# A change to a kernel

A Trainium2 kernel in raw Bass. Each change is traced through the code before it is run; then its result is given, and at the end why.

## The inputs

From the reference program:

~~~python
kernel_name = 'mk_adj_resnorm_d4_adj_r2_ca4e2f'
~~~

The reference program's inputs, by name, type and shape:

~~~text
x: float32 [1354, 256]
adj: float32 [1354, 1354]
L0_gnn_weight: float32 [256, 256]
L1_gnn_W_sa: float32 [256, 256]
L1_gnn_a_sa: float32 [1, 512]
L1_gnn_W_gcnb: float32 [256, 256]
L1_gnn_b_gcnb: float32 [256]
L1_gnn_Wa: float32 [1, 512]
L1_gnn_ba: float32 [1]
L1_gnn_Wb: float32 [1, 512]
L1_gnn_bb: float32 [1]
L2_gnn_W: float32 [256, 256]
L2_gnn_b: float32 [256]
L3_gnn_W_stack: float32 [2, 256, 512]
~~~

## The kernel

This version passes the check below. Parts that the changes do not touch are left out, as marked.

~~~python
from contextlib import ExitStack
import concourse.bass as bass
from concourse import mybir
F32 = mybir.dt.float32
BF16 = mybir.dt.bfloat16
F32R = mybir.dt.float32r
ALU = mybir.AluOpType
ACT = mybir.ActivationFunctionType
AX = mybir.AxisListType
P = 128
BANK = 512
LN_EPS = 1e-5
ATTN_EPS = 1e-5
SLOPE = 0.01
# ... lines 15 to 17 left out
        self.sem = sem
class Own:
    def __init__(self, eng, sem):
        self.eng, self.sem, self.n = eng, sem, 0
# ... lines 22 to 25 left out
    def link(self, ins):
        self.eng.wait_ge(self.sem, self.mark(ins))
def gnn_stack(nc, x, adj, w0, w_sa, a_sa, w_gcn, b_gcn, wa, ba, wb, bb, w2, b2, w3, out):
    N, D = x.shape
    T = -(-N // P)
    FULL = N // P
    TAIL = N - FULL * P
    NP = T * P
    KD = D // P
    assert D == 2 * P and T - FULL == 1 and w3.shape[0] == 2
    CH = [(c, min(c + BANK, N)) for c in range(0, N, BANK)]
    NC = len(CH)
    EB = BANK // P
    BANKS_T = -(-T // EB)
    RING = 4
# ... lines 41 to 51 stand in the diff
        return g * EB, min(g * EB + EB, T)
    ctx = ExitStack()
    with ctx:
# ... lines 55 to 57 left out
        def sem(name):
            return Count(ctx.enter_context(nc.semaphore(name)))
        adjT = sb("adjT", [P, T, NP])
        x_all = sb("x_all", [P, T, D])
        xs = sb("xs", [P, 2, D])
        vbuf = sb("vbuf", [P, 4, D])
        ident = sb("ident", [P, P])
        identb = sb("identb", [P, P], BF16)
        ones = sb("ones", [P, P])
# ... lines 67 to 76 left out
        es = early("es", 8 * BANK, [P, 2, BANK])
        W2 = sb("W2", [P, KD, D])
        W2_base = nc.sbuf_base - KD * D * 4
        W3 = sb("W3", [P, 2, KD, 2 * D])
# ... lines 81 to 102 left out
        rden = sb("rden", [P, G, EB])
# ... lines 104 to 107 left out
        LONG = NP * 4
        SLOT = T * D * 4
        FEAT = -(-T * 2 * (D + 2) * 4 // 32) * 32
        at_e, at_z = 0, FEAT
        at_h, at_x, at_p = at_z + SLOT, at_z + 2 * SLOT, at_z + 3 * SLOT
        at_n = at_p + SLOT
        at_s = at_n + LONG
        at_m = at_s + LONG
# ... lines 116 to 120 left out
        def at(name, offset, shape, dt=F32):
            return nc.alloc_sbuf_tensor_at(name, shape, dt, offset=base + offset)
# ... lines 123 to 139 left out
        rows2 = at("rows2", at_h, [P, 2, NP])
        hT = at("hT", at_h, [P, KD, NP])
        cT = at("cT", at_h, [P, KD, NP])
        xb = at("xb", at_x, [P, T, D])
        xp5 = at("xp5", at_p, [P, T, D])
        nslb = at("nslb", at_n, [P, NP])
        esumb = at("esumb", at_s, [P, NP])
        mask_at = [at_m + b * LONG for b in range(3)] + [at_n, at_g, at_s]
        maskT = [at(f"maskT{b}", o, [P, NP], F32R) for b, o in enumerate(mask_at)]
        signs = at("signs", at_g, [P, 2, NP], BF16)
        M3 = at("M3", at_w, [P, 2, KD, D])
        W3T = at("W3T", at_e + 3 * LONG + 8 * D, [P, 2, KD, D])
# ... lines 152 to 161 stand in the diff
        def bankb(b):
            return psum[:, b, :].bitcast(BF16)
        adj_in = [sem("adj_in_0"), sem("adj_in_1"), sem("adj_in_2")]
# ... lines 165 to 178 left out
        class Norm:
            def __init__(s, n):
                s.var_ready, s.rstd_ready, s.x_ready = sem(n + "_var_ready"), sem(n + "_rstd_ready"), sem(n + "_x_ready")
        NA, NB, NM = Norm("binary"), Norm("attn"), Norm("mean")
# ... lines 183 to 196 left out
        class Ready:
            xT_ready, proj_ready = sem("mean_xT_ready"), sem("mean_proj_ready")
        C = Ready
        q_done, qT_ready, s_done, st_ready, rm_step = sem("q_done"), sem("qT_ready"), sem("s_done"), sem("st_ready"), sem("rm_step")
        max_turned, negmax_ready, dgm_ready, max_ready = (
# ... lines 202 to 207 stand in the diff
        NG = Norm("gat")
        block = ctx.enter_context(nc.Block())
        def chunk(g):
# ... lines 211 to 217 stand in the diff
        def tiles_to(g):
            return sum(len(tiles(n)) for n in range(g))
        @block.sync
        def _(sp):
# ... lines 222 to 226 left out
            for g in range(BANKS_T):
                t0, t1 = grp(g)
                t1 = min(t1, FULL)
                sp.dma_start(x_all[:, t0:t1, :], x[t0 * P:t1 * P, :].rearrange("(t p) d -> p t d", p=P)).then_inc(x_in[g].sem, 16)
            sp.wait_ge(pads_zero.sem, 1)
            sp.dma_start(x_all[0:64, FULL, :], x[FULL * P:FULL * P + 64, :]).then_inc(x_in[BANKS_T - 1].sem, 16)
            sp.dma_start(x_all[64:TAIL, FULL, :], x[FULL * P + 64:N, :]).then_inc(x_in[BANKS_T - 1].sem, 16)
# ... lines 234 to 238 left out
            sp.dma_start(adj_rows[64:TAIL, b, 0:N], adj[FULL * P + 64:N, :]).then_inc(adj_in_tail.sem, 16)
            sp.dma_start(W2[:, :, :], w2.rearrange("(k p) n -> p k n", p=P)).then_inc(late_in.sem, 16)
            for l in range(2):
                sp.dma_start(W3[:, l, :, :], w3[l].rearrange("(k p) n -> p k n", p=P)).then_inc(late_in.sem, 16)
# ... lines 243 to 259 left out
        def _(pool):
            nc.gpsimd.memset(ident[:, :], 0.0).then_inc(pool_chain.sem, 1)
# ... lines 262 to 281 left out
            def rsqrt(nm, i):
                r = kk(i)
                pool.wait_ge(nm.var_ready.sem, i + 1)
                nc.gpsimd.tensor_tensor(rstd[0:r, i % 4, :], veps[0:r, i % 4, :], nhalf[0:r, :], ALU.pow)\
                    .then_inc(nm.rstd_ready.sem, 1)
            for i in range(T):
                rsqrt(NA, i)
            for i in range(T):
                r = kk(i)
                pool.wait_ge(NA.x_ready.sem, T)
                nc.gpsimd.tensor_scalar(xp5[0:r, i, :], x_all[0:r, i, :], 0.5, 1.0, ALU.add, ALU.mult).then_inc(xp5_ready.sem, 1)
# ... lines 293 to 306 left out
            def add_bias2(i):
                r = kk(i)
                pool.wait_ge(b2_scaled.sem, i + 1)
                nc.gpsimd.tensor_tensor(bias2[0:r, i, :], bias2[0:r, i, :], x_all[0:r, i, :], ALU.add).then_inc(xb2_ready.sem, 1)
# ... lines 311 to 316 left out
            def add_probs(g, j):
# ... lines 318 to 320 left out
                if j == 0:
                    if g >= 2:
                        pool.wait_ge(gat_den.sem, g - 1)
                    nc.gpsimd.tensor_copy(e, buf(g)[:, 0, 0:w]).then_inc(es_added.sem, 1)
                else:
                    pool.wait_ge(es_added.sem, g * T + j)
                    nc.gpsimd.tensor_tensor(es[0:r, g % 2, 0:w], es[0:r, g % 2, 0:w], buf(g)[0:r, j, 0:w], ALU.add)\
                        .then_inc(es_added.sem, 1)
            for g in range(G - 2):
                for j in range(T):
# ... lines 331 to 345 stand in the diff
            own = Own(act, act_own.sem)
            act.dma_start(w0n[:, :, :], w0.rearrange("(k p) d -> p k d", p=P)).then_inc(w0_in.sem, 16)
            def adj_evac(i):
                if i >= PARTS:
                    act.wait_ge(agga_done.sem, i - PARTS + 1)
                for g in range(BANKS_T):
                    k0, k1 = grp(g)
                    act.wait_ge(adjT_turned.sem, i * BANKS_T + g + 1)
                    src = bank((i % 2) * BANKS_T + g, 0, (k1 - k0) * P).rearrange("p (k n) -> p k n", n=P)
                    nc.scalar.activation(adjT[:, k0:k1, i * P:(i + 1) * P], src, ACT.Copy)
                    nc.scalar.activation(hi[:, i % PARTS, k0:k1, :], src, ACT.Copy).then_inc(adjT_banks_read.sem, 1)
# ... lines 357 to 360 left out
            nc.scalar.activation(w0T[:, :, :], bankb(7)[:, 0:KD * D].rearrange("p (k n) -> p k n", k=KD),
                                 ACT.Copy).then_inc(w0T_ready.sem, 1)
            for g in range(BANKS_T):
                t0, t1 = grp(g)
                act.wait_ge(pos_ps.sem, g + 1)
                nc.scalar.activation(posT[:, :, t0 * P:t1 * P],
                                     bankb(3 + g).rearrange("p (k n) -> p k n", k=KD)[:, :, 0:(t1 - t0) * P],
                                     ACT.Copy).then_inc(posT_ready.sem, 1)
            for i in range(1, T):
                adj_evac(i)
            def degree(n, rows, src, dst):
                act.wait_ge(act_own.sem, own.mark(nc.scalar.activation(signs[0:rows, n % 2, 0:N], src, ACT.Sign)))
# ... lines 373 to 421 left out
            def w3T_evac(l):
                if l == 1:
                    act.wait_ge(m3_ps.sem, 1)
                for half in range(2):
                    act.wait_ge(w3_turned.sem, 2 * l + half + 1)
                    nc.scalar.activation(W3T[:, half, :, :], bank(half).rearrange("p (k n) -> p k n", k=KD),
                                         ACT.Copy).then_inc(w3T_ready.sem, 1)
            def m3_evac(l):
                act.wait_ge(m3_ps.sem, l + 1)
                nc.scalar.activation(M3[:, l, :, :], bank(2).rearrange("p (k n) -> p k n", k=KD),
                                     ACT.Copy).then_inc(m3_ready.sem, 1)
            def gate(i):
                r = kk(i)
                act.wait_ge(gate_in.sem, i + 1)
                nc.scalar.activation(vbuf[0:r, i % 4, :], vbuf[0:r, i % 4, :], ACT.Tanh, scale=0.5).then_inc(gate_ready.sem, 1)
            def high_half(i):
                r = kk(i)
                act.wait_ge(NB.x_ready.sem, i + 1)
                nc.scalar.activation(xhl[0:r, i, 0, :], x_all[0:r, i, :], ACT.Copy).then_inc(xh_ready.sem, 1)
            def scale_b2(i):
# ... lines 442 to 445 left out
                nc.scalar.activation(bias2[0:r, i, :], b2b[0:r, :], ACT.Copy, scale=brow[0:r, i:i + 1]).then_inc(b2_scaled.sem, 1)
# ... lines 447 to 457 left out
            for c, (c0, c1) in enumerate(CH):
                for m in range(KD):
                    act.wait_ge(c_done.sem, c * KD + m + 1)
                    nc.scalar.activation(cT[:, m, c0:c1], bank(c * KD + m, 0, c1 - c0), ACT.Copy).then_inc(cT_ready.sem, 1)
            def xT_evac(i):
                r = kk(i)
                act.wait_ge(c_turned.sem, i + 1)
                nc.scalar.activation(xT[0][:, :, i * P:i * P + r], bank(2 + i % 2, 0, KD * P)
                                     .rearrange("p (k n) -> p k n", k=KD)[:, :, 0:r], ACT.Copy).then_inc(C.xT_ready.sem, 1)
            def wh_evac(i):
                r = kk(i)
                act.wait_ge(wh_done.sem, i + 1)
                nc.scalar.activation(Wh[0][0:r, i, :], psum[0:r, 5, 0:D], ACT.Copy).then_inc(C.proj_ready.sem, 1)
            def q_evac(g):
# ... lines 472 to 484 stand in the diff
                if g >= 1:
                    act.wait_ge(max_ready.sem, g)
                for n, i in enumerate(tiles(g)):
                    r = kk(i)
                    nc.scalar.activation(dg[0:r, n, :], ident[0:r, :], ACT.Copy, scale=negmax[0:r, n:n + 1]).then_inc(dgm_ready.sem, 1)
            def exp_probs(g, j):
                r, w = kk(j), chunk(g)[2]
                act.wait_ge(sub_done.sem, g * T + j + 1)
                nc.scalar.activation(buf(g)[0:r, j, 0:w], buf(g)[0:r, j, 0:w], ACT.Exp).then_inc(prob_ready.sem, 1)
# ... lines 494 to 500 stand in the diff
                    act.wait_ge(rden_spread.sem, g)
                for n, i in enumerate(tiles(g)):
                    r = kk(i)
                    nc.scalar.activation(dgd[0:r, n, :], ident[0:r, :], ACT.Copy, scale=rden[0:r, g, n:n + 1]).then_inc(dgd_ready.sem, 1)
            def rdb_evac(g):
                w = chunk(g)[2]
                act.wait_ge(rden_spread.sem, g + 1)
                if g >= 1:
                    act.wait_ge(gat_read.sem, g)
# ... lines 510 to 517 stand in the diff
                if s >= 1:
                    wh_evac(s - 1)
                if s == 6:
                    q_evac(0)
                if s >= 7:
                    st_copy(0, s - 7)
# ... lines 524 to 608 stand in the diff
            own.link(nc.vector.memset(x_all[:, FULL, :], 0.0))
            nc.vector.memset(adj_rows[:, :, N:NP], 0.0).then_inc(pads_zero.sem, 1)
            nc.vector.memset(rdeg[:, :], 0.0)
            nc.vector.memset(attraw[:, :, :], 0.0)
            nc.vector.memset(xdot[:, :, :], 0.0)
            own.link(nc.vector.memset(Ub[:, :, :, :], 0.0))
            dve.wait_ge(w0_in.sem, 16)
            own.link(nc.vector.tensor_scalar(w0neg[:, :, :], w0n[:, :, :], 0.0, None, ALU.is_lt))
# ... lines 617 to 626 left out
            def positive(g):
                t0, t1 = grp(g)
                dve.wait_ge(x_in[g].sem, 48 if g == BANKS_T - 1 else 16)
                nc.vector.tensor_scalar(pos[:, t0:t1, :], x_all[:, t0:t1, :], 0.0, None, ALU.is_gt).then_inc(pos_ready.sem, 1)
# ... lines 631 to 651 left out
            def norm_stats(nm, i, v):
                r = kk(i)
                own.link(nc.vector.bn_stats(stats[0:r, i % 4, :], v))
                nc.vector.memset(idle[:, :], 0.0)
                own.link(nc.vector.bn_aggr(mv[0:r, i % 4, :], stats[0:r, i % 4, :]))
                nc.vector.tensor_scalar(veps[0:r, i % 4, :], mv[0:r, i % 4, 1:2], LN_EPS, None, ALU.add).then_inc(nm.var_ready.sem, 1)
# ... lines 658 to 797 left out
            def run_max(g, j):
                r, w, n = kk(j), chunk(g)[2], g * T + j
                m, src = rm[0:r, g % 2, 0:w], psum[0:r, SB[n % 3], 0:w]
                dve.wait_ge(s_done.sem, n + 1)
                if j == 0:
                    if g >= 2:
                        dve.wait_ge(max_turned.sem, g - 1)
                    nc.vector.tensor_copy(m, src).then_inc(rm_step.sem, 1)
                else:
                    dve.wait_ge(rm_step.sem, n)
                    nc.vector.tensor_tensor(m, src, m, ALU.max).then_inc(rm_step.sem, 1)
            def max_reduce(g):
                dve.wait_ge(max_turned.sem, g + 1)
                if g >= 1:
                    dve.wait_ge(dgm_ready.sem, tiles_to(g))
                whole = [i for i in tiles(g) if kk(i) == P]
                last = nc.vector.tensor_reduce(negmax[:, 0:len(whole)], bank(6, 0, len(whole) * P).rearrange("p (t n) -> p t n", n=P),
                                               AX.X, ALU.max, negate=True)
                if len(whole) < len(tiles(g)):
                    n = len(whole)
                    last = nc.vector.tensor_reduce(negmax[0:TAIL, n:n + 1], psum[0:TAIL, 6, n * P:(n + 1) * P], AX.X, ALU.max, negate=True)
                last.then_inc(negmax_ready.sem, 1)
            def soft_step(g, j):
                c0, c1, w = chunk(g)
                if j < T:
                    r = kk(j)
                    if j == 0:
                        dve.wait_ge(max_ready.sem, g + 1)
                    dve.wait_ge(st_ready.sem, g * T + j + 1)
                    nc.vector.tensor_tensor(buf(g)[0:r, j, 0:w], buf(g)[0:r, j, 0:w], psum[0:r, 7, 0:w], ALU.add).then_inc(sub_done.sem, 1)
                if j >= 2:
                    r = kk(j - 2)
                    dve.wait_ge(es_added.sem, g * T + j - 1)
                    nc.vector.tensor_tensor(buf(g)[0:r, j - 2, 0:w], buf(g)[0:r, j - 2, 0:w], adjT[0:r, j - 2, c0:c1], ALU.mult)\
                        .then_inc(pt_ready.sem, 1)
            def rden_cols(g):
# ... lines 834 to 866 stand in the diff
            def finish_out(i):
                r = kk(i)
                if i >= 2:
                    dve.wait_ge(out_done[i % 2].sem, 16 * (i // 2))
                dve.wait_ge(NG.rstd_ready.sem, i + 1)
                nc.vector.tensor_scalar(xs[0:r, i % 2, :], vbuf[0:r, i % 4, :], mv[0:r, i % 4, 0:1], rstd[0:r, i % 4, :], ALU.subtract,
# ... lines 873 to 950 stand in the diff
            pe.wait_ge(ident_ready.sem, 2)
            def adj_turn(i):
# ... lines 953 to 1038 left out
            def spread_left(c):
                c0, c1 = CH[c]
# ... lines 1041 to 1160 left out
            def c_proj(i):
                r = kk(i)
                pe.wait_ge(cT_ready.sem, KD * ((i * P) // BANK + 1))
                if i == 0:
                    pe.wait_ge(gate_in.sem, T)
                if i >= 2:
                    pe.wait_ge(NM.var_ready.sem, i - 1)
# ... lines 1168 to 1171 left out
            def turn_mean(i):
                r = kk(i)
                pe.wait_ge(NM.x_ready.sem, i + 1)
                if i >= 2:
                    pe.wait_ge(C.xT_ready.sem, i - 1)
                if i == 0:
                    pe.wait_ge(cT_ready.sem, NC * KD)
# ... lines 1179 to 1181 left out
            def wh_mean(i):
                r = kk(i)
                pe.wait_ge(C.xT_ready.sem, i + 1)
                if i >= 1:
                    pe.wait_ge(C.proj_ready.sem, i)
                for k in range(KD):
                    last = nc.tensor.matmul(psum[0:r, 5, 0:D], xT[0][:, k, i * P:i * P + r], W3[:, 0, k, 0:D],
                                            start=(k == 0), stop=(k == KD - 1))
                last.then_inc(wh_done.sem, 1)
            def q_mul(g):
                l = g // NC
                c0, c1, w = chunk(g)
                if l == 0:
                    pe.wait_ge(C.xT_ready.sem, tiles(g)[-1] + 1)
                else:
                    pe.wait_ge(xT1_ready.sem, g - NC + 1)
# ... lines 1198 to 1214 stand in the diff
                l, r, n = g // NC, kk(j), g * T + j
                c0, c1, w = chunk(g)
                if j == 0:
                    pe.wait_ge(qT_ready.sem, KD * (g + 1))
                if l == 0:
                    pe.wait_ge(C.xT_ready.sem, j + 1)
                else:
# ... lines 1222 to 1227 stand in the diff
                last.then_inc(s_done.sem, 1)
            def max_turn(g):
# ... lines 1230 to 1238 stand in the diff
                last.then_inc(max_turned.sem, 1)
# ... lines 1240 to 1245 stand in the diff
                    r = kk(i)
                    pe.wait_ge(dgm_ready.sem, tiles_to(g) + n + 1)
                    last = nc.tensor.matmul(bank(7, n * P, n * P + r), ones[0:r, :], dg[0:r, n, 0:r], start=True, stop=True)
                last.then_inc(max_ready.sem, 1)
            def sum_t(g, j):
                r, w = kk(j), chunk(g)[2]
                pe.wait_ge(pt_ready.sem, g * T + j + 1)
                if j == 0:
                    if g >= 1:
# ... lines 1255 to 1280 stand in the diff
                    last = nc.tensor.matmul(bank(6, n * P, n * P + r), ones[0:r, :], dgd[0:r, n, 0:r], start=True, stop=True)
                last.then_inc(rden_spread.sem, 1)
            def wh1(i):
                r = kk(i)
                pe.wait_ge(xT1_ready.sem, (i * P) // BANK + 1)
# ... lines 1286 to 1318 stand in the diff
                if s < T:
                    turn_mean(s)
                if s + 4 < T:
# ... lines 1322 to 1324 left out
                if s == 6:
                    q_mul(0)
                if s >= 7:
                    s_tile(0, s - 7)
# ... lines 1329 to 1403 stand in the diff
    import numpy as _np
    import concourse.bacc as _bacc
    from concourse import mybir as _mybir
# ... lines 1407 to 1417 left out
~~~

## The check

Each version is built for the chip and then run in the instruction-level simulator with its race detector on. The run must end, and the outputs must be finite and agree with the reference within bounds. A version can fail by a data race, a semaphore race, a deadlock, NaN or inf, wrong values, a read of memory that it has not written, or a refusal by the build. The simulator fills memory that was never written with NaN and refuses most reads of bytes that still belong to an earlier tile. The race detector takes semaphore waits and drains, with what follows from them, as order. Queue order serves between TensorE's matmuls and transposes, except in the row-tile case below; on another engine it does not order a compute instruction's write after an earlier compute instruction's read, whatever the distance. It also counts as data races, when nothing orders them, two engines on one PSUM bank and 32-partition quadrant, reads included; two matmuls from different row tiles of one tiling mode into one bank and quadrant; and two Pool instructions in which different Q7 cores both read or both write the same 16 partitions, the cores being counted from each operand's start partition. A wait on an engine's compute instruction covers its earlier compute instructions. Most reads of SBUF or PSUM bytes last written under another tensor's name are refused, padding included.

## Change 1, to the kernel above

~~~diff
--- before.py
+++ after.py
@@ -41,11 +41,13 @@
     MASKS = 6
     PARTS = 3
     XW = [6, 7, 3, 4, 5, 6]
-    LATE = {2: 2, 5: 3, 8: 4}
-    RM2 = [0, 0, 0, 0, 2, 1, 2, 2, 1, 1, 1]
-    QB = [0, 5, 2, 5, 5, 5]
+    QB = [(0, 1), (2, 3), (5, 0), (0, 1), (0, 1), (2, 3)]
     SB = [0, 1, 4]
     G = 2 * NC
+    LEAD_S = 4
+    CROSS = 2 * EB
+    WB = [5, 7, 5, 7, 5, 7, 5, 7, 5, 6, 5]
+    YB = [5, 5, 5, 5, 5, 2, 5, 2]
     def kk(k):
         return P if k < FULL else TAIL
     def grp(g):
@@ -152,10 +154,11 @@
         Wh = [at("Wh0", 0, [P, T, D]), at("Wh1", at_h, [P, T, D])]
         xT = [at("xT0", SLOT, [P, KD, NP]), at("xT1", at_z, [P, KD, NP])]
         QT = at("QT", at_x, [P, KD, NP])
-        ST = [at("ST0", at_p, [P, T, BANK]), at("ST1", at_m, [P, T, BANK]), at("ST2", 0, [P, T, BANK])]
+        ST = [at("ST0", at_p, [P, T, BANK]), at("ST1", at_m, [P, T, BANK])]
         rdb = nc.alloc_sbuf_tensor_at("rdb", [P, BANK], F32, offset=dots_base)
         dgd = nc.alloc_sbuf_tensor_at("dgd", [P, EB, P], F32, offset=W2_base)
-        x1n = at("x1n", at_x, [P, T, D])
+        x1n = at("x1n", 0, [P, T - CROSS, D])
+        tmp2 = at("tmp2", 4 * D * EB, [P, KD, BANK])
         psum = ctx.enter_context(nc.psum_tensor("psum", [P, 8, BANK], F32))
         def bank(b, lo_=0, hi_=BANK):
             return psum[:, b, lo_:hi_]
@@ -202,6 +205,7 @@
             sem("max_turned"), sem("negmax_ready"), sem("dgm_ready"), sem("max_ready"))
         sub_done, prob_ready, es_added, pt_ready = sem("sub_done"), sem("prob_ready"), sem("es_added"), sem("pt_ready")
         sum_done, gat_den, gat_read, xT1_ready = sem("sum_done"), sem("gat_den"), sem("gat_read"), sem("xT1_ready")
+        yT_ready, y_turned, y_read = sem("yT_ready"), sem("y_turned"), sem("y_read")
         rden_ready, dgd_ready, rden_spread, rdb_ready = sem("rden_ready"), sem("dgd_ready"), sem("rden_spread"), sem("rdb_ready")
         wh1_done, wh1_ready, x1_turned, x1n_ready, out_ready = (
             sem("wh1_done"), sem("wh1_ready"), sem("x1_turned"), sem("x1n_ready"), sem("out_ready"))
@@ -211,7 +215,7 @@
             c0, c1 = CH[g % NC]
             return c0, c1, c1 - c0
         def buf(g):
-            return ST[2] if g == G - 1 else ST[g % 2]
+            return ST[g % 2]
         def tiles(g):
             c0, c1, _ = chunk(g)
             return range(c0 // P, -(-c1 // P))
@@ -331,15 +335,13 @@
                     add_probs(g, j)
             for j in range(T):
                 add_probs(G - 2, j)
-                if j == 6:
-                    rsqrt(NG, 0)
-                if j == 9:
-                    rsqrt(NG, 1)
+                if 6 <= j < 6 + EB:
+                    rsqrt(NG, j - 6)
             for j in range(T):
                 add_probs(G - 1, j)
-                if j in LATE:
-                    rsqrt(NG, LATE[j])
-            for i in range(2 + len(LATE), T):
+                if 5 <= j < 5 + EB:
+                    rsqrt(NG, EB + j - 5)
+            for i in range(CROSS, T):
                 rsqrt(NG, i)
         @block.scalar
         def _(act):
@@ -472,13 +474,13 @@
                 c0, c1, w = chunk(g)
                 for m in range(KD):
                     act.wait_ge(q_done.sem, g * KD + m + 1)
-                    nc.scalar.activation(QT[:, m, c0:c1], bank(QB[g] + m, 0, w), ACT.Copy).then_inc(qT_ready.sem, 1)
+                    nc.scalar.activation(QT[:, m, c0:c1], bank(QB[g][m], 0, w), ACT.Copy).then_inc(qT_ready.sem, 1)
             def st_copy(g, j):
                 r, w = kk(j), chunk(g)[2]
                 n = g * T + j
                 act.wait_ge(rm_step.sem, n + 1)
                 if j == 0 and g >= 2:
-                    act.wait_ge(sum_done.sem, min(g - 1, NC))
+                    act.wait_ge(sum_done.sem, g - 1)
                 nc.scalar.activation(buf(g)[0:r, j, 0:w], psum[0:r, SB[n % 3], 0:w], ACT.Copy).then_inc(st_ready.sem, 1)
             def max_diag(g):
                 act.wait_ge(negmax_ready.sem, g + 1)
@@ -494,7 +496,7 @@
             def wh1_evac(i):
                 r = kk(i)
                 act.wait_ge(wh1_done.sem, i + 1)
-                nc.scalar.activation(Wh[1][0:r, i, :], psum[0:r, 2 + i % 2, 0:D], ACT.Copy).then_inc(wh1_ready.sem, 1)
+                nc.scalar.activation(Wh[1][0:r, i, :], psum[0:r, WB[i], 0:D], ACT.Copy).then_inc(wh1_ready.sem, 1)
             def den_diag(g):
                 act.wait_ge(rden_ready.sem, g + 1)
                 if g >= 1:
@@ -510,8 +512,11 @@
                 nc.scalar.activation(rdb[:, 0:w], bank(6, 0, w), ACT.Copy).then_inc(rdb_ready.sem, 1)
             def x1_copy(i):
                 r = kk(i)
-                act.wait_ge(x1_turned.sem, i + 1)
-                nc.scalar.activation(x1n[0:r, i, :], psum[0:r, i % 2, 0:D], ACT.Copy).then_inc(x1n_ready.sem, 1)
+                act.wait_ge(x1_turned.sem, i - CROSS + 1)
+                if i == CROSS:
+                    act.wait_ge(sum_done.sem, NC)
+                nc.scalar.activation(x1n[0:r, i - CROSS, :], psum[0:r, 5, 0:D], ACT.Copy)\
+                    .then_inc(x1n_ready.sem, 1)
             for s in range(T + 1):
                 if s < T:
                     xT_evac(s)
@@ -524,85 +529,61 @@
             for j in range(T - 6, T):
                 st_copy(0, j)
             q_evac(1)
+            max_diag(0)
             q_evac(2)
-            for j in range(3):
-                st_copy(1, j)
-            max_diag(0)
-            st_copy(1, 3)
-            st_copy(1, 4)
-            for j in range(T):
-                exp_probs(0, j)
-                if j + 5 < T:
-                    st_copy(1, j + 5)
-            max_diag(1)
-            for j in range(4):
-                exp_probs(1, j)
-            den_diag(0)
-            n = 0
-            for j in range(4, T):
-                exp_probs(1, j)
-                if j == 6:
-                    rdb_evac(0)
-                for _ in range(RM2[j]):
-                    st_copy(2, n)
-                    n += 1
-            while n < T:
-                st_copy(2, n)
-                n += 1
+            def both(g, s):
+                st_copy(g + 1, s)
+                exp_probs(g, s)
+            for g in (0, 1):
+                for s in range(T):
+                    both(g, s)
+                    if g == 1 and s == 0:
+                        den_diag(0)
+                    if g == 1 and s == 2:
+                        rdb_evac(0)
+                max_diag(g + 1)
             q_evac(3)
-            max_diag(2)
-            for j in range(T):
-                exp_probs(2, j)
-            den_diag(1)
-            st_copy(3, 0)
-            st_copy(3, 1)
-            rdb_evac(1)
-            st_copy(3, 2)
-            st_copy(3, 3)
+            for s in range(CROSS):
+                both(2, s)
+                if s == 0:
+                    den_diag(1)
+                if s == 2:
+                    rdb_evac(1)
+            for s in range(CROSS, T):
+                exp_probs(2, s)
             den_diag(2)
-            st_copy(3, 4)
-            st_copy(3, 5)
+            q_evac(4)
+            for i in range(2):
+                wh1_evac(i)
             rdb_evac(2)
-            for j in range(6, T):
+            for i in range(2, 4):
+                wh1_evac(i)
+            for j in range(CROSS, T):
                 st_copy(3, j)
-            for i in range(4):
+            for i in range(4, 6):
                 wh1_evac(i)
+            q_evac(5)
             max_diag(3)
-            for i in range(4, T):
+            for i in range(6, T):
                 wh1_evac(i)
-            for j in range(7):
-                exp_probs(3, j)
-            q_evac(4)
-            for j in range(7, T):
-                exp_probs(3, j)
-                st_copy(4, j - 7)
-            for j in range(T - 7, T):
-                st_copy(4, j)
-            q_evac(5)
-            for j in range(4):
-                st_copy(5, j)
+            for s in range(T):
+                both(3, s)
+                if s >= CROSS:
+                    x1_copy(s)
             max_diag(4)
-            for j in range(4, 7):
-                st_copy(5, j)
-            for j in range(T):
-                if j + 7 < T:
-                    st_copy(5, j + 7)
-                exp_probs(4, j)
-                if j == 4:
-                    x1_copy(0)
-                    x1_copy(1)
-                if j == 8:
-                    x1_copy(2)
-            x1_copy(3)
+            for s in range(T):
+                both(4, s)
+                if s == 0:
+                    den_diag(3)
+                if s == 2:
+                    rdb_evac(3)
             max_diag(5)
             for j in range(T):
                 exp_probs(5, j)
-                if j == 4:
-                    x1_copy(4)
-                if j == 7:
-                    x1_copy(5)
-            for i in range(6, T):
-                x1_copy(i)
+                if j == 0:
+                    den_diag(4)
+                if j == 2:
+                    rdb_evac(4)
         @block.vector
         def _(dve):
             own = Own(dve, dve_own.sem)
@@ -834,33 +815,41 @@
                 dve.wait_ge(gat_den.sem, g + 1)
                 whole = [n for n in tiles(g) if kk(n) == P]
                 n = len(whole)
-                last = nc.vector.reciprocal(rden[:, g, 0:n], bank(5, 0, n))
+                last = nc.vector.reciprocal(rden[:, g, 0:n], bank(6, 0, n))
                 if n < len(tiles(g)):
-                    last = nc.vector.reciprocal(rden[0:TAIL, g, n:n + 1], psum[0:TAIL, 5, n:n + 1])
+                    last = nc.vector.reciprocal(rden[0:TAIL, g, n:n + 1], psum[0:TAIL, 6, n:n + 1])
                 last.then_inc(rden_ready.sem, 1)
             def finish_t(g):
+                l = g // NC
                 c0, c1, w = chunk(g)
-                t = vbuf[:, :, :].rearrange("p (k a) n -> p k (a n)", k=KD)[:, :, 0:w]
+                t = (tmp2[:, :, :] if l else vbuf[:, :, :].rearrange("p (k a) n -> p k (a n)", k=KD))[:, :, 0:w]
                 dve.wait_ge(rdb_ready.sem, g + 1)
                 dve.wait_ge(sum_done.sem, g + 1)
                 nc.vector.tensor_tensor(t, psum[:, 2:4, 0:w], rdb[:, 0:w].unsqueeze(1).to_broadcast([P, KD, w]), ALU.mult)\
                     .then_inc(gat_read.sem, 1)
                 dve.wait_ge(gat_read.sem, g + 1)
-                own.link(nc.vector.tensor_tensor(t, t, xT[0][:, :, c0:c1], ALU.add))
-                nc.vector.scalar_tensor_tensor(out=xT[1][:, :, c0:c1], in0=t, scalar=SLOPE, in1=t, op0=ALU.mult, op1=ALU.max)\
-                    .then_inc(xT1_ready.sem, 1)
+                own.link(nc.vector.tensor_tensor(t, t, xT[l][:, :, c0:c1], ALU.add))
+                if l:
+                    nc.vector.scalar_tensor_tensor(out=QT[:, :, c0:c1], in0=t, scalar=SLOPE, in1=t, op0=ALU.mult, op1=ALU.max)\
+                        .then_inc(yT_ready.sem, 1)
+                else:
+                    nc.vector.scalar_tensor_tensor(out=xT[1][:, :, c0:c1], in0=t, scalar=SLOPE, in1=t, op0=ALU.mult, op1=ALU.max)\
+                        .then_inc(xT1_ready.sem, 1)
+            def finish_y(i):
+                r = kk(i)
+                v = vbuf[0:r, i % 4, :]
+                dve.wait_ge(y_turned.sem, i + 1)
+                nc.vector.tensor_tensor(v, psum[0:r, YB[i], 0:D], x_all[0:r, i, :], ALU.add)\
+                    .then_inc(y_read.sem, 1)
+                dve.wait_ge(y_read.sem, i + 1)
+                norm_stats(NG, i, v)
             def finish_n(i):
-                r, g = kk(i), NC + (i * P) // BANK
+                r, n = kk(i), i - CROSS
                 v = vbuf[0:r, i % 4, :]
-                if i == tiles(g)[0]:
-                    rden_cols(g)
-                    dve.wait_ge(rden_ready.sem, g + 1)
-                dve.wait_ge(x1n_ready.sem, i + 1)
-                dve.wait_ge(sum_done.sem, NC + i + 1)
-                n = i - tiles(g)[0]
-                nc.vector.scalar_tensor_tensor(out=v, in0=psum[0:r, 2 + i % 2, 0:D], scalar=rden[0:r, g, n:n + 1],
-                                               in1=x1n[0:r, i, :], op0=ALU.mult, op1=ALU.add).then_inc(gat_read.sem, 1)
-                dve.wait_ge(gat_read.sem, NC + i + 1)
+                dve.wait_ge(x1n_ready.sem, n + 1)
+                dve.wait_ge(sum_done.sem, G + n)
+                own.link(nc.vector.scalar_tensor_tensor(out=v, in0=psum[0:r, SB[n], 0:D], scalar=rden[0:r, G - 1, n:n + 1],
+                                                        in1=x1n[0:r, n, :], op0=ALU.mult, op1=ALU.add))
                 own.link(nc.vector.scalar_tensor_tensor(out=v, in0=v, scalar=SLOPE, in1=v, op0=ALU.mult, op1=ALU.max))
                 own.link(nc.vector.tensor_tensor(v, v, x_all[0:r, i, :], ALU.add))
                 norm_stats(NG, i, v)
@@ -873,78 +862,62 @@
                                         ALU.mult).then_inc(out_ready.sem, 1)
             for j in range(T):
                 run_max(0, j)
-            for j in range(3):
-                run_max(1, j)
             max_reduce(0)
-            run_max(1, 3)
-            run_max(1, 4)
-            for j in range(T + 2):
-                soft_step(0, j)
-                if j + 5 < T:
-                    run_max(1, j + 5)
-            max_reduce(1)
-            for j in range(4):
-                soft_step(1, j)
-            rden_cols(0)
-            n = 0
-            for j in range(4, T + 2):
-                soft_step(1, j)
-                if j == 6:
-                    finish_t(0)
-                for _ in range(RM2[j] if j < T else 0):
-                    run_max(2, n)
-                    n += 1
-            while n < T:
-                run_max(2, n)
-                n += 1
-            max_reduce(2)
-            for j in range(T + 2):
-                soft_step(2, j)
-            rden_cols(1)
-            run_max(3, 0)
-            run_max(3, 1)
-            finish_t(1)
-            run_max(3, 2)
-            run_max(3, 3)
+            def both(g, s):
+                if s < T:
+                    run_max(g + 1, s)
+                soft_step(g, s)
+            for g in (0, 1):
+                for s in range(T + 2):
+                    both(g, s)
+                    if g == 1 and s == 0:
+                        rden_cols(0)
+                    if g == 1 and s == 2:
+                        finish_t(0)
+                max_reduce(g + 1)
+            for s in range(CROSS):
+                both(2, s)
+                if s == 0:
+                    rden_cols(1)
+                if s == 2:
+                    finish_t(1)
+            for s in range(CROSS, T + 2):
+                soft_step(2, s)
             rden_cols(2)
-            run_max(3, 4)
-            run_max(3, 5)
             finish_t(2)
-            for j in range(6, T):
+            for j in range(CROSS, T):
                 run_max(3, j)
             max_reduce(3)
-            for j in range(T + 2):
-                soft_step(3, j)
-                if j >= 7 and j < T:
-                    run_max(4, j - 7)
-            for j in range(T - 7, T):
-                run_max(4, j)
-            for j in range(4):
-                run_max(5, j)
+            for s in range(T + 2):
+                both(3, s)
             max_reduce(4)
-            for j in range(4, 7):
-                run_max(5, j)
-            for j in range(T + 2):
-                if j + 7 < T:
-                    run_max(5, j + 7)
-                soft_step(4, j)
-                if j == 6:
-                    finish_n(0)
-                if j == 7:
-                    finish_out(0)
-                if j == 9:
-                    finish_n(1)
-                if j == 10:
-                    finish_out(1)
+            for s in range(T + 2):
+                both(4, s)
+                if s == 0:
+                    rden_cols(3)
+                if s == 2:
+                    finish_t(3)
+                if 6 <= s < 6 + EB:
+                    finish_y(s - 6)
+                if 7 <= s < 7 + EB:
+                    finish_out(s - 7)
             max_reduce(5)
-            for j in range(T + 2):
-                soft_step(5, j)
-                if j in LATE:
-                    finish_n(LATE[j])
-                if j - 1 in LATE:
-                    finish_out(LATE[j - 1])
-            for i in range(2 + len(LATE), T):
-                finish_n(i)
+            for s in range(T + 2):
+                soft_step(5, s)
+                if s == 0:
+                    rden_cols(4)
+                if s == 3:
+                    finish_t(4)
+                if 5 <= s < 5 + EB:
+                    finish_y(EB + s - 5)
+                if 6 <= s < 6 + EB:
+                    finish_out(EB + s - 6)
+            rden_cols(5)
+            dve.wait_ge(rden_ready.sem, G)
+            finish_n(CROSS)
+            for i in range(CROSS, T):
+                if i + 1 < T:
+                    finish_n(i + 1)
                 finish_out(i)
         @block.tensor
         def _(pe):
@@ -1198,17 +1171,19 @@
                 if g == 0:
                     pe.wait_ge(cT_ready.sem, NC * KD)
                 if g == 1:
+                    pe.wait_ge(C.xT_ready.sem, T)
+                if g == 2:
                     pe.wait_ge(C.proj_ready.sem, T)
-                    pe.wait_ge(NM.var_ready.sem, T)
+                    pe.wait_ge(st_ready.sem, T - 1)
                 if g == 3:
-                    pe.wait_ge(rdb_ready.sem, 1)
-                if g >= 4:
-                    pe.wait_ge(rdb_ready.sem, NC)
-                    pe.wait_ge(negmax_ready.sem, 4)
-                    pe.wait_ge(qT_ready.sem, KD * g)
+                    pe.wait_ge(st_ready.sem, NC * T)
+                if g == 4:
+                    pe.wait_ge(st_ready.sem, NC * T + CROSS)
+                if g == 5:
+                    pe.wait_ge(gat_read.sem, NC)
                 for m in range(KD):
                     for k in range(KD):
-                        last = nc.tensor.matmul(bank(QB[g] + m, 0, w), M3[:, l, k, m * P:(m + 1) * P], xT[l][:, k, c0:c1],
+                        last = nc.tensor.matmul(bank(QB[g][m], 0, w), M3[:, l, k, m * P:(m + 1) * P], xT[l][:, k, c0:c1],
                                                 start=(k == 0), stop=(k == KD - 1))
                     last.then_inc(q_done.sem, 1)
             def s_tile(g, j):
@@ -1222,6 +1197,10 @@
                     pe.wait_ge(xT1_ready.sem, (j * P) // BANK + 1)
                 if n >= 3:
                     pe.wait_ge(st_ready.sem, n - 2)
+                if g == 1 and j == 1:
+                    pe.wait_ge(qT_ready.sem, KD * 3)
+                if g == 3 and j == CROSS + 1:
+                    pe.wait_ge(qT_ready.sem, KD * 5)
                 for k in range(KD):
                     last = nc.tensor.matmul(psum[0:r, SB[n % 3], 0:w], xT[l][:, k, j * P:j * P + r], QT[:, k, c0:c1],
                                             start=(k == 0), stop=(k == KD - 1))
@@ -1230,9 +1209,12 @@
                 pe.wait_ge(rm_step.sem, T * (g + 1))
                 if g >= 1:
                     pe.wait_ge(negmax_ready.sem, g)
-                pe.wait_ge(qT_ready.sem, KD * [3, 3, 4, 4, 6, 6][g])
-                if 2 <= g <= 3:
-                    pe.wait_ge(rdb_ready.sem, g - 1 if g == 2 else NC)
+                if g == 0:
+                    pe.wait_ge(NM.var_ready.sem, T)
+                if g == NC + 1:
+                    pe.wait_ge(wh1_ready.sem, T)
+                if g >= 2:
+                    pe.wait_ge(rdb_ready.sem, [1, 3, 3, 4][g - 2])
                 for n, i in enumerate(tiles(g)):
                     r = kk(i)
                     last = nc.tensor.transpose(psum[0:r, 6, n * P:(n + 1) * P], rm[:, g % 2, n * P:n * P + r], ident[:, :])
@@ -1240,6 +1222,8 @@
             def max_spread(g):
                 if g >= 1:
                     pe.wait_ge(sub_done.sem, T * g)
+                    if g == NC:
+                        pe.wait_ge(wh1_ready.sem, CROSS)
                 else:
                     pe.wait_ge(NM.var_ready.sem, T)
                 for n, i in enumerate(tiles(g)):
@@ -1255,26 +1239,25 @@
                         pe.wait_ge(gat_read.sem, g)
                     else:
                         pe.wait_ge(C.proj_ready.sem, T)
-                        pe.wait_ge(qT_ready.sem, KD * NC)
+                        pe.wait_ge(qT_ready.sem, KD * 2)
+                    if g == NC:
+                        pe.wait_ge(qT_ready.sem, KD * G)
+                        pe.wait_ge(wh1_ready.sem, T)
                 for m in range(KD):
-                    last = nc.tensor.matmul(bank(2 + m, 0, w), Wh[0][0:r, j, m * P:(m + 1) * P], buf(g)[0:r, j, 0:w],
+                    last = nc.tensor.matmul(bank(2 + m, 0, w), Wh[g // NC][0:r, j, m * P:(m + 1) * P], buf(g)[0:r, j, 0:w],
                                             start=(j == 0), stop=(j == T - 1))
                 if j == T - 1:
                     last.then_inc(sum_done.sem, 1)
             def den(g):
                 pe.wait_ge(es_added.sem, T * (g + 1))
-                pe.wait_ge(qT_ready.sem, KD * [3, 4, 4, 6, 6, 6][g])
+                pe.wait_ge(negmax_ready.sem, [2, 3, 3, 5, 6, 6][g])
                 if g >= 1:
-                    pe.wait_ge(rden_ready.sem, g)
+                    pe.wait_ge(rdb_ready.sem, min(g, G - 1))
                 for n, i in enumerate(tiles(g)):
                     r = kk(i)
-                    last = nc.tensor.matmul(psum[0:r, 5, n:n + 1], es[:, g % 2, n * P:n * P + r], ones[:, 0:1], start=True, stop=True)
+                    last = nc.tensor.matmul(psum[0:r, 6, n:n + 1], es[:, g % 2, n * P:n * P + r], ones[:, 0:1], start=True, stop=True)
                 last.then_inc(gat_den.sem, 1)
             def spread_rden(g):
-                pe.wait_ge(negmax_ready.sem, min(g + 2, NC))
-                if g >= 1:
-                    pe.wait_ge(rdb_ready.sem, g)
-                pe.wait_ge(qT_ready.sem, KD * [3, 4, 4][g])
                 for n, i in enumerate(tiles(g)):
                     r = kk(i)
                     pe.wait_ge(dgd_ready.sem, tiles_to(g) + n + 1)
@@ -1286,33 +1269,50 @@
                 if i >= 2:
                     pe.wait_ge(wh1_ready.sem, i - 1)
                 else:
-                    pe.wait_ge(gat_read.sem, NC)
+                    pe.wait_ge(qT_ready.sem, KD * NC)
+                    pe.wait_ge(sub_done.sem, NC * T)
+                if WB[i] == 6:
+                    pe.wait_ge(negmax_ready.sem, NC + 1)
                 for k in range(KD):
-                    last = nc.tensor.matmul(psum[0:r, 2 + i % 2, 0:D], xT[1][:, k, i * P:i * P + r], W3[:, 1, k, 0:D],
+                    last = nc.tensor.matmul(psum[0:r, WB[i], 0:D], xT[1][:, k, i * P:i * P + r], W3[:, 1, k, 0:D],
                                             start=(k == 0), stop=(k == KD - 1))
                 last.then_inc(wh1_done.sem, 1)
             def turn_x1(i):
                 r = kk(i)
-                pe.wait_ge(st_ready.sem, G * T)
-                if i >= 2:
-                    pe.wait_ge(x1n_ready.sem, i - 1)
+                pe.wait_ge(xT1_ready.sem, NC)
+                pe.wait_ge(wh1_ready.sem, T)
+                if i > CROSS:
+                    pe.wait_ge(x1n_ready.sem, i - CROSS)
                 for k in range(KD):
-                    last = nc.tensor.transpose(psum[0:r, i % 2, k * P:(k + 1) * P], xT[1][:, k, i * P:i * P + r], ident[:, :])
+                    last = nc.tensor.transpose(psum[0:r, 5, k * P:(k + 1) * P],
+                                               xT[1][:, k, i * P:i * P + r], ident[:, :])
                 last.then_inc(x1_turned.sem, 1)
-            def sum_n(i):
-                r, g = kk(i), NC + (i * P) // BANK
-                b = 2 + i % 2
-                n = i - tiles(g)[0]
-                pe.wait_ge(gat_read.sem, NC + max(i - 1, 0))
+            def turn_y(i):
+                r = kk(i)
+                pe.wait_ge(yT_ready.sem, (i * P) // BANK + 1)
                 if i == 0:
-                    pe.wait_ge(wh1_ready.sem, T)
-                for j in range(T):
-                    q = kk(j)
-                    if n == 0:
-                        pe.wait_ge(pt_ready.sem, g * T + j + 1)
-                    last = nc.tensor.matmul(psum[0:r, b, 0:D], buf(g)[0:q, j, n * P:n * P + r], Wh[1][0:q, j, :],
+                    pe.wait_ge(x1n_ready.sem, T - CROSS)
+                elif i <= EB:
+                    pe.wait_ge(y_read.sem, i)
+                else:
+                    pe.wait_ge(y_read.sem, i - 1)
+                if YB[i] == 2:
+                    pe.wait_ge(gat_read.sem, G - 1)
+                for k in range(KD):
+                    last = nc.tensor.transpose(psum[0:r, YB[i], k * P:(k + 1) * P],
+                                               QT[:, k, i * P:i * P + r], ident[:, :])
+                last.then_inc(y_turned.sem, 1)
+            def sum_last(j):
+                q = kk(j)
+                pe.wait_ge(pt_ready.sem, (G - 1) * T + j + 1)
+                if j == 0:
+                    pe.wait_ge(st_ready.sem, G * T)
+                for n, i in enumerate(range(CROSS, T)):
+                    r = kk(i)
+                    last = nc.tensor.matmul(psum[0:r, SB[n], 0:D], buf(G - 1)[0:q, j, n * P:n * P + r], Wh[1][0:q, j, :],
                                             start=(j == 0), stop=(j == T - 1))
-                last.then_inc(sum_done.sem, 1)
+                    if j == T - 1:
+                        last.then_inc(sum_done.sem, 1)
             for i in range(4):
                 c_proj(i)
             for s in range(T + 1):
@@ -1329,75 +1329,95 @@
             for j in range(T - 6, T):
                 s_tile(0, j)
             q_mul(1)
+            max_turn(0)
             q_mul(2)
-            for j in range(T):
-                s_tile(1, j)
-                if j == 2:
-                    max_turn(0)
-                if j == 4:
-                    max_spread(0)
+            s_tile(1, 0)
+            max_spread(0)
+            for s in range(1, LEAD_S):
+                s_tile(1, s)
             for j in range(T):
                 sum_t(0, j)
-                if j == 3:
+                if j + LEAD_S < T:
+                    s_tile(1, j + LEAD_S)
+                if j == T - LEAD_S:
                     max_turn(1)
-                if j == 5:
+                if j == T - 2:
                     max_spread(1)
             den(0)
-            for j in range(T):
-                s_tile(2, j)
-                if j == 1:
+            for s in range(LEAD_S):
+                s_tile(2, s)
+                if s == 1:
                     spread_rden(0)
-            q_mul(3)
             for j in range(T):
                 sum_t(1, j)
-                if j == 3:
+                if j + LEAD_S < T:
+                    s_tile(2, j + LEAD_S)
+                if j == T - LEAD_S:
                     max_turn(2)
-                if j == 5:
+                if j == T - 2:
                     max_spread(2)
+                    q_mul(3)
             den(1)
-            s_tile(3, 0)
-            s_tile(3, 1)
-            spread_rden(1)
-            s_tile(3, 2)
-            s_tile(3, 3)
+            for s in range(LEAD_S):
+                s_tile(3, s)
+                if s == 1:
+                    spread_rden(1)
             for j in range(T):
                 sum_t(2, j)
+                if j + LEAD_S < CROSS:
+                    s_tile(3, j + LEAD_S)
             den(2)
-            s_tile(3, 4)
-            s_tile(3, 5)
+            q_mul(4)
+            wh1(0)
             spread_rden(2)
-            for j in range(6, T):
+            for i in range(1, 4):
+                wh1(i)
+            for j in range(CROSS, T):
                 s_tile(3, j)
-            for i in range(4):
+            wh1(4)
+            wh1(5)
+            q_mul(5)
+            max_turn(3)
+            wh1(6)
+            wh1(7)
+            max_spread(3)
+            for i in range(CROSS, T):
                 wh1(i)
-            max_turn(3)
-            for i in range(4, 7):
-                wh1(i)
-            max_spread(3)
-            for i in range(7, T):
-                wh1(i)
-            q_mul(4)
+            for s in range(LEAD_S):
+                s_tile(4, s)
             for j in range(T):
-                s_tile(4, j)
-            q_mul(5)
+                sum_t(3, j)
+                if j + LEAD_S < T:
+                    s_tile(4, j + LEAD_S)
+                if j < T - CROSS:
+                    turn_x1(CROSS + j)
+                if j == T - LEAD_S:
+                    max_turn(4)
+                if j == T - 2:
+                    max_spread(4)
+            den(3)
+            for s in range(LEAD_S):
+                s_tile(5, s)
+                if s == 1:
+                    spread_rden(3)
             for j in range(T):
-                s_tile(5, j)
-                if j == 3:
-                    max_turn(4)
-                if j == 6:
-                    max_spread(4)
-            turn_x1(0)
-            turn_x1(1)
-            for g in range(NC, G):
-                den(g)
-                for i in tiles(g):
-                    sum_n(i)
-                    if i + 2 < T:
-                        turn_x1(i + 2)
-                    if i == 1:
-                        max_turn(5)
-                    if i == 2:
-                        max_spread(5)
+                sum_t(4, j)
+                if j + LEAD_S < T:
+                    s_tile(5, j + LEAD_S)
+                if 2 <= j < 2 + EB:
+                    turn_y(j - 2)
+                if j == T - LEAD_S:
+                    max_turn(5)
+                if j == T - 2:
+                    max_spread(5)
+            den(4)
+            for j in range(T):
+                sum_last(j)
+                if j == 0:
+                    spread_rden(4)
+                if 3 <= j < 3 + EB:
+                    turn_y(EB + j - 3)
+            den(5)
 _INS = ['x', 'adj', 'L0_gnn_weight', 'L1_gnn_W_sa', 'L1_gnn_a_sa', 'L1_gnn_W_gcnb', 'L1_gnn_b_gcnb', 'L1_gnn_Wa',
         'L1_gnn_ba', 'L1_gnn_Wb', 'L1_gnn_bb', 'L2_gnn_W', 'L2_gnn_b', 'L3_gnn_W_stack']
 def kernel(**inputs):
~~~

### Trace

**Step 1. The hunks, in order.**
- Constants: `LATE` and `RM2` go. `QB` becomes bank pairs. `LEAD_S = 4`, `CROSS = 8`, `WB` and `YB` arrive.
- Tensors: `ST[2]` goes, `x1n` shrinks to 3 tiles at offset 0, `tmp2` is added at offset 4096.
- Semaphores: `yT_ready`, `y_turned`, `y_read`. `buf(g)` becomes `ST[g % 2]`.
- Pool: new places for `rsqrt(NG, i)`.
- ScalarE: `q_evac`, `st_copy`, `wh1_evac` and `x1_copy` change banks or waits, and the issue order is rewritten around `both(g, s)`.
- VectorE: denominators move to bank 6, `finish_t` also serves layer 1, `finish_y` is new, `finish_n` covers tiles 8 to 10, new order.
- TensorE: new waits in `q_mul`, `s_tile`, `max_turn`, `max_spread`, `sum_t`, `den`, `wh1`, `turn_x1`. New `turn_y` and `sum_last`, new order.

**Step 2. Sizes.** `WB` has 11 entries, so T = 11. `CH` gives NC = 3, hence G = 6; EB = 4, CROSS = 8 and T - CROSS = 3. SLOT is 11·256·4 = 11264 bytes.
`Wh[0]` covers bytes 0..11264. `x1n` takes 0..3072 and `tmp2` 4096..8192, both inside it. Do they overwrite live `Wh[0]`? Its last reader is `sum_t(2, 10)`. `x1_copy(8)` waits `sum_done` at NC = 3, and layer 1's first `finish_t` waits `sum_done` at 4. Both are ordered after it.

**Step 3. `q_mul(1)` and `q_mul(2)`.** Banks 2 and 3 held `turn_mean` output. `pe.wait_ge(C.xT_ready.sem, T)` follows all evacuations of them.
`q_mul(2)` uses banks 5 and 0. Bank 5 is released by `C.proj_ready` at 11. Bank 0 holds S tiles n = 0, 3, 6, 9, and `st_ready` at T - 1 = 10 covers n = 9. `s_tile(1, 1)` is n = 12 in bank 0, and its `qT_ready` wait at 6 covers `q_evac(2)`.

**Step 4. Round g = 0.** TensorE issues `s_tile(1, 0..3)`, then `sum_t(0, j)` followed by `s_tile(1, j + 4)`. `sum_t(0, 0)` needs `pt_ready` 1, from VectorE's `both(0, 2)`, whose `run_max(1, 2)` needs `s_tile(1, 2)`, already issued. In general `sum_t(0, j)` needs S tile j + 2 while j + 3 has been issued, so the lead of four suffices.
`max_turn(1)` at j = 7 comes after `s_tile(1, 10)` at j = 6. `max_spread(1)` at j = 9 needs `max_diag(1)`, which needs nothing from `sum_t(0, 10)`. The round finishes.

**Step 5. Bank 6 in rounds 1 and 2.** `den(0)` waits `negmax_ready` 2, after the read of `max_turn(1)`. `spread_rden(0)` waits `dgd_ready`, which follows `rden_ready` and so the denominator read. `max_turn(2)` waits `rdb_ready` 1. `den(1)` waits `negmax_ready` 3 and `rdb_ready` 1. `den(2)` waits `negmax_ready` 3 and `rdb_ready` 2. Each write has the previous reader's increment in front.
For ST0, `st_copy(2, 0)` waits `sum_done` 1.

**Step 6. The crossing.** `q_mul(4)` waits `st_ready` 33 + 8 = 41, so banks 0 and 1 (n = 39, 40) are free. `wh1(0)` and `wh1(1)` take banks 5 and 7 after `qT_ready` 6 and `sub_done` 33. From i = 2, `wh1_ready` at i - 1 frees the bank used two tiles earlier. `wh1(9)` uses bank 6 after `negmax_ready` 4, and `wh1(10)` returns to bank 5 after evacuation 8.
`max_spread(3)` waits `wh1_ready` 8. ScalarE issues `max_diag(3)` before `wh1_evac(6)`, and `max_diag(3)` needs only `max_turn(3)`, issued before `wh1(6)`. No cycle arises here.

**Step 7. Round g = 3 on TensorE.** It issues `s_tile(4, 0..3)`, then:
`sum_t(3, j)`, `if j + LEAD_S < T: s_tile(4, j + LEAD_S)`, `if j < T - CROSS: turn_x1(CROSS + j)`.
- j = 0: `sum_t(3, 0)`, `s_tile(4, 4)`, `turn_x1(8)`. For i = 8 the test `i > CROSS` is false. `xT1_ready` 3 and `wh1_ready` 11 are met.
- j = 1: `sum_t(3, 1)`, `s_tile(4, 5)`, `turn_x1(9)`. Here `pe.wait_ge(x1n_ready.sem, i - CROSS)` asks for `x1n_ready` at 1.

Can ScalarE supply that 1 while TensorE stands there? The printed increment is in `x1_copy`. ScalarE's order is:
`for s in range(T): both(3, s); if s >= CROSS: x1_copy(s)`.
So `x1_copy(8)` comes after `both(3, 8)`, which begins with `st_copy(4, 8)`.

**Step 8. What `st_copy(4, 8)` needs.** n = 4·11 + 8 = 52, so `act.wait_ge(rm_step.sem, n + 1)` asks for 53. That increment is `run_max(4, 8)`, which does `dve.wait_ge(s_done.sem, n + 1)`, also 53. `s_done` reaches 53 only with `s_tile(4, 8)`, which TensorE issues at j + 4 = 8, that is at j = 4.
TensorE is held at j = 1, where the last S tile issued is `s_tile(4, 5)` and `s_done` is at most 50. The chain closes: `turn_x1(9)` waits for `x1_copy(8)`, which sits behind `st_copy(4, 8)`, which waits for `run_max(4, 8)`, which waits for `s_tile(4, 8)`, which sits behind `turn_x1(9)`.

**Step 9. Is there an escape?** Could ScalarE run `x1_copy(8)` early? The Trainium skill's PSUM page states that the ScalarE and VectorE queues are strict FIFO. Could TensorE pass the held transpose? Its tensor engine page allows only weight loads to be pulled ahead, with matmuls starting and completing in program order. The wait also stands in TensorE's own stream before the later matmuls.
Could `x1n_ready` already hold a count? `x1_copy` has no call before this loop, and no printed line elsewhere increments that semaphore. The cycle does not depend on timing: ScalarE stops no later than `st_copy(4, 6)`, since `s_tile(4, 6)` is issued at j = 2.

**Step 10. The remaining places, briefly.** `turn_y(0)` waits `x1n_ready` 3 before reusing bank 5. `finish_t(3)` and `finish_t(4)` write chunks 0 and 1 of `QT`. `sum_done` 4 and 5 are reached only after the S matmuls of rounds 3 and 4, in TensorE order, so those `QT` reads are done. `sum_last` takes banks 0, 1 and 4 after `st_ready` 66. None of this is reached.

**Step 11. Weighing.** The bank and buffer reuses followed above are covered by their waits, and no earlier race was found. The cycle in steps 7 and 8 holds on every schedule. The forecast is a hang: TensorE stuck at `turn_x1(9)`, with ScalarE and VectorE short of S tile 52.

Verdict before the run: it deadlocks (chance of passing: 3 in 100).

### Result

The version deadlocked.

~~~text
DeadlockException: Deadlock detected!
simulate(): machine quiescent with 23 timeline(s) still parked — deadlock:
  Core 0: DVE waits for PE, PE waits for ACT, ACT waits for DVE.
  Core 0: DVE is stuck at I-2500 (EventSemaphore, just
~~~

## Trying a fix

Steps 7 and 8 found this cycle. The message's DVE, PE and ACT waits match `run_max`, `turn_x1(9)` and `st_copy`; the text at I-2500 is cut. The transposes must follow `s_tile(4, 8)`, yet precede `max_spread(4)`, since `max_diag(4)` follows `x1_copy(10)`.

~~~diff
--- before.py
+++ after.py
@@ -1390,6 +1390,6 @@
                 if j + LEAD_S < T:
                     s_tile(4, j + LEAD_S)
-                if j < T - CROSS:
-                    turn_x1(CROSS + j)
+                if CROSS - 1 <= j < T - 1:
+                    turn_x1(j + 1)
                 if j == T - LEAD_S:
                     max_turn(4)
~~~

Transposes 8, 9 and 10 now stand at j = 7, 8 and 9. All S tiles of round 4 are issued by j = 6, so `x1_copy(8)` and `x1_copy(9)` can supply the counts. Transpose 10 still precedes `max_spread(4)`, whose diagonal follows `x1_copy(10)`. Bank 5 keeps its waits. The later `turn_y` and `sum_last` rounds trace through without a cycle, but the first run never reached them, and a race there is the main risk. Chance of passing: 83 in 100.

The patched version passed the check.

The pass bears out the cause and the new placement; the patched version was not run on a chip. The patch cures the cycle, adds no wait and keeps the crossing. It gives up issuing the transposes at j = 0 to 2. "The transposes must follow `s_tile(4, 8)`" is too wide: with ScalarE's order kept, that binds `turn_x1(9)` and `turn_x1(10)`; `turn_x1(8)` waits for no copy. `turn_x1(10)` must also follow `s_tile(4, 9)`, because it waits for `x1_copy(9)`, which stands behind `st_copy(4, 9)`. The patch meets both bounds. The later rounds' new lines show no second cycle.

## Why change 1 failed

The rule comes from the code's waits plus in-order queues: a wait whose increment lies behind it in a closed chain never ends. Before the change, `turn_x1` waited for `st_ready` at G * T, and TensorE had issued every S tile by then, so no copy could sit behind a missing one.

A chip would hang too (not run): the PSUM page makes ScalarE and VectorE strict FIFO, the tensor engine page keeps matmuls in order, and the hang page names unsatisfiable waits as a cause.

The trace in hindsight. The forecast was right, by the real cause. Steps 7 and 8 decided it, and step 9 closed the escapes.

Step 11's "short of S tile 52" is not where the engines park. The first missing tile is n = 50, `s_tile(4, 6)`, as step 9's `st_copy(4, 6)` implies; n = 52 only names the tile ahead of `x1_copy(8)`.

Step 6's "`max_diag(3)` needs only `max_turn(3)`" omits `act.wait_ge(max_ready.sem, g)`, which asks for 3. `max_spread(2)` supplies that earlier, so the conclusion stands.

The deadlock left step 10's later accesses unreached in that run; the patched version keeps those lines and passed. Steps 7 and 8 rest on printed lines. Step 9's search for another increment of `x1n_ready` could cover only the printed lines; the deadlock agrees with what it found.

To carry over. When a change interleaves a single-buffered PSUM turn and its copy with another tile stream, line up the loop trip at which each in-order queue issues them. The copy must not sit behind a tile that the producer issues only after its next turn.
